# A change to a kernel

A Trainium2 kernel in raw Bass for eight cores. Each change is traced through the code before it is run; then its result is given, and at the end why.

## The kernel

This version passes the check below. Parts that the changes do not touch are left out, as marked.

~~~python
import math
import numpy as np
import concourse.bass as bass
import concourse.mybir as mybir
# ... lines 5 to 10 stand in the diff
NCORES = 8
BL = 2
T = 2048
D = 1024
EC = 8
H = 16
DH = 64
HFF = 4096
HC = HFF // 128
LN_EPS = 1e-5
SBUF_BASE = 18432
SBUF_LIMIT = 229376
class Arena:
    def __init__(self, nc):
# ... lines 25 to 31 stand in the diff
            raise RuntimeError(f"SBUF overflow at {name}: {self.off}")
        return t
def ap3(t, offset, pattern):
    return bass.AP(t, offset, pattern)
def chunk_view(h, s, t0, n):
    return h.ap()[s].rearrange("(c p) t -> p c t", p=128)[:, :, t0:t0 + n]
def ln_row_stats(e, st, src, w, n, mm, mm_val, var):
    e.wait_ge(mm, mm_val)
    e.tensor_scalar_mul(out=st[0:1, 0:2 * w], in0=src[0:1, 0:2 * w], scalar1=1.0 / n)
    e.drain()
    e.tensor_mul(out=st[0:1, 2 * w:3 * w], in0=st[0:1, 0:w], in1=st[0:1, 0:w])
    e.drain()
    e.tensor_sub(out=st[0:1, 2 * w:3 * w], in0=st[0:1, w:2 * w],
                 in1=st[0:1, 2 * w:3 * w]).then_inc(var, 1)
def ln_row_rstd(e, st, lnc, w, var, var_val, rstd):
    e.wait_ge(var, var_val)
    e.activation(out=st[0:1, 2 * w:3 * w], in_=st[0:1, 2 * w:3 * w], func=AF.Ln,
                 bias=lnc[0:1, 0:1])
    e.drain()
    e.activation(out=st[0:1, w:2 * w], in_=st[0:1, 2 * w:3 * w], func=AF.Exp,
                 scale=lnc[0:1, 1:2]).then_inc(rstd, 1)
def ln_bcast_out(e, mu, rs, bank, w, bc, bc_val, done):
    e.wait_ge(bc, bc_val)
    e.copy(out=mu[:, :], in_=bank[:, 0:w])
    e.copy(out=rs[:, :], in_=bank[:, w:2 * w]).then_inc(done, 1)
def phase1(nc, dr, pb):
    TT = 256
    NT = (T // TT) * BL
    sems = []
    def sem(name):
        sems.append(nc.alloc_semaphore(name))
        return sems[-1]
    A = Arena(nc)
# ... lines 65 to 70 left out
    xin = [A.alloc(f"p1_xin{i}", 128, EC * TT, F32) for i in range(2)]
    xb = A.alloc("p1_xb", 128, EC * TT, BF16)
    sqx = A.alloc("p1_sqx", 128, EC * TT, BF16)
    xln = A.alloc("p1_xln", 128, EC * TT, BF16)
# ... lines 75 to 83 left out
    s1 = A.alloc("p1_s1", 128, EC * TT, F32)
# ... lines 85 to 88 left out
    muB = A.alloc("p1_muB", 128, TT, F32)
    rstdB = A.alloc("p1_rstdB", 128, TT, F32)
    muB2 = A.alloc("p1_muB2", 128, TT, F32)
    rstdB2 = A.alloc("p1_rstdB2", 128, TT, F32)
    stat = A.alloc("p1_stat", 1, 4 * TT, F32)
    onesr = A.alloc("p1_onesr", 1, 128, F32)
    onesc = A.alloc("p1_onesc", 128, 1, BF16)
    lnc = A.alloc("p1_lnc", 1, 2, F32)
    cpp = [A.alloc(f"p1_cpp{s}", 128, EC, F32) for s in range(BL)]
    caa = [A.alloc(f"p1_caa{s}", 128, EC, F32) for s in range(BL)]
# ... lines 99 to 105 stand in the diff
    d_cp = [sem(f"p1_x_copied{i}") for i in range(2)]
    d_st = sem("p1_x1_stored")
    wexp = sem("p1_wdec_exp")
    init = sem("p1_init")
    xcast = sem("p1_x_cast")
    sq1 = sem("p1_sq1")
    mm1 = sem("p1_ln1_sums")
    var1 = sem("p1_ln1_var")
# ... lines 114 to 160 left out
    def v3(t):
        return ap3(t, 0, [[EC * TT, 128], [TT, EC], [1, TT]])
    def b3(t):
        return ap3(t, 0, [[TT, 128], [0, EC], [1, TT]])
# ... lines 165 to 168 left out
    def edge(t, a):
        return ap3(t, a, [[EC * (TT + 1), 128], [TT + 1, EC], [1, 1]])
    def col(t):
        return ap3(t, 0, [[EC, 128], [1, EC], [0, 1]])
# ... lines 173 to 175 left out
    def sync(e):
# ... lines 177 to 179 left out
        for i in range(NT):
            s, t0 = place(i)
            if i >= 2:
                e.wait_ge(d_cp[i % 2], 16 * (i // 2))
                e.wait_ge(xcast, i - 1)
                e.wait_ge(lnsub, i - 1)
            e.dma_start(out=v3(xin[i % 2]),
                        in_=chunk_view(dr["x0"], s, t0, TT)).then_inc(d_x[i % 2], 16)
        e.wait_ge(d_vec, 64)
        e.wait_ge(d_dec, 16)
# ... lines 190 to 197 stand in the diff
        def ln1_part(i):
            s, t0 = place(i)
            e.wait_ge(d_x[i % 2], 16 * (i // 2 + 1))
            e.dma_start(out=chunk_view(dr["x1"], s, t0, TT),
                        in_=v3(xin[i % 2])).then_inc(d_cp[i % 2], 16)
            e.wait_ge(xcast, i + 1)
            if i >= 1:
                e.wait_ge(xar, i)
            if i >= 3:
                e.wait_ge(mm2, i - 2)
            e.drain()
            e.tensor_mul(out=sqx[:, :], in0=xb[:, :], in1=xb[:, :]).then_inc(sq1, 1)
            e.wait_ge(dif, i + 1)
            if i == 0:
                e.wait_ge(d_vec, 64)
            e.tensor_tensor(out=v3(s3), in0=v3(s1), in1=cb3(tmv), op=ALU.mult)
            e.drain()
            if i >= 1:
                e.wait_ge(mv, 4 * i)
            e.tensor_add(out=xvb[:, :], in0=s3[:, :], in1=sqx[:, :]).then_inc(xav, 1)
        def out_part(i):
# ... lines 219 to 222 left out
            e.tensor_mul(out=sqx[:, :], in0=xb2[:, :], in1=xb2[:, :]).then_inc(sq2, 1)
            e.wait_ge(pomul, i + 1)
            e.wait_ge(d_cp[i % 2], 16 * (i // 2 + 1))
            e.dma_start(out=chunk_view(dr["x1"], s, t0, TT), in_=v3(s1),
                        accum_op=ALU.add).then_inc(d_st, 16)
        def wkv_part(i):
# ... lines 229 to 235 left out
            e.tensor_tensor(out=v3(s2), in0=v3(kbuf[i % 2]), in1=cb3(ufir),
                            op=ALU.add).then_inc(uk, 1)
            e.wait_ge(aact, i + 1)
            e.wait_ge(bsub, i + 1)
            e.tensor_tensor(out=v3(s3), in0=v3(s1), in1=pv3(bbx, 0),
                            op=ALU.mult).then_inc(den1, 1)
# ... lines 242 to 246 left out
            e.tensor_add(out=s1[:, :], in0=s1[:, :], in1=s2[:, :]).then_inc(num3, 1)
# ... lines 248 to 260 left out
        e.wait_ge(d_w, 64)
        e.wait_ge(d_st, 16 * NT)
    def vector(e):
# ... lines 264 to 275 left out
        def ln1_part(i):
# ... lines 277 to 279 left out
            e.wait_ge(d_x[i % 2], 16 * (i // 2 + 1))
# ... lines 281 to 285 left out
            e.tensor_tensor(out=v3(s1), in0=v3(xt), in1=b3(muB),
                            op=ALU.subtract).then_inc(lnsub, 1)
            e.drain()
            e.tensor_tensor(out=v3(xln), in0=v3(s1), in1=b3(rstdB),
                            op=ALU.mult).then_inc(lnmul, 1)
# ... lines 291 to 391 left out
        def ln1_part(i):
            s = i % 2
            e.wait_ge(d_x[i % 2], 16 * (i // 2 + 1))
            if i >= 1:
                e.wait_ge(mm1, i)
            e.copy(out=xb[:, :], in_=xin[i % 2][:, :]).then_inc(xcast, 1)
            ln_row_rstd(e, stat, lnc, TT, var1, i + 1, rstd1)
            if i >= 1:
                e.wait_ge(lnmul, i)
            ln_bcast_out(e, muB, rstdB, pb[4], TT, bc1, i + 1, mu1)
            e.wait_ge(mm1, i + 1)
            e.copy(out=ap3(sqx, 0, [[EC * TT, 128], [TT, EC], [1, 1]]),
                   in_=col(cxc[s])).then_inc(xx0, 1)
            e.wait_ge(lnmul, i + 1)
            e.drain()
            e.copy(out=ap3(sqx, 1, [[EC * TT, 128], [TT, EC], [1, TT - 1]]),
                   in_=ap3(xln, 0, [[EC * TT, 128], [TT, EC], [1, TT - 1]])).then_inc(xxs, 1)
# ... lines 409 to 453 left out
    def tensor(e):
        def sums(bank, src, sq, first, first_val, second, second_val, done):
            e.wait_ge(first, first_val)
            for c in range(EC):
                e.matmul(pb[bank][0:1, 0:TT], onesc[:, 0:1], src[:, c * TT:(c + 1) * TT],
                         start=(c == 0), stop=(c == EC - 1))
            e.wait_ge(second, second_val)
            for c in range(EC):
                ins = e.matmul(pb[bank][0:1, TT:2 * TT], onesc[:, 0:1],
                               sq[:, c * TT:(c + 1) * TT],
                               start=(c == 0), stop=(c == EC - 1))
            ins.then_inc(done, 1)
        def ln1_part(i):
            if i >= 1:
                e.wait_ge(mu1, i)
            sums(4, xb, sqx, xcast, i + 1, sq1, i + 1, mm1)
            e.wait_ge(rstd1, i + 1)
            e.matmul(pb[4][:, 0:2 * TT], onesr[0:1, :], stat[0:1, 0:2 * TT],
                     start=True, stop=True).then_inc(bc1, 1)
        def proj(i, w, src, banks, ready, out, mm, other):
            e.wait_ge(ready, i + 1)
            for dc in range(EC):
                g = dc // 2
                bank = pb[banks[g % 2]]
# ... lines 478 to 484 left out
                for ec in range(EC):
                    ins = e.matmul(bank[:, (dc % 2) * TT:(dc % 2 + 1) * TT],
# ... lines 487 to 489 left out
                if dc % 2 == 1:
                    ins.then_inc(mm, 1)
        def proj_part(i):
            if i == 0:
                e.wait_ge(d_w, 64)
# ... lines 495 to 497 left out
        def out_part(i):
            e.wait_ge(rw, i + 1)
            for cc in range(EC):
                if cc % 2 == 0 and (i > 0 or cc > 0):
                    e.wait_ge(eo, 4 * i + cc // 2)
                for dc in range(EC):
                    ins = e.matmul(pb[3][:, (cc % 2) * TT:(cc % 2 + 1) * TT],
# ... lines 505 to 507 left out
                if cc % 2 == 1:
                    ins.then_inc(mo, 1)
# ... lines 510 to 516 left out
        ln1_part(0)
        proj_part(0)
        ln1_part(1)
        for i in range(NT):
# ... lines 521 to 524 left out
            if i + 2 < NT:
                ln1_part(i + 2)
        out_part(NT - 1)
    with nc.Block() as block:
        block.sync(sync)
        block.gpsimd(gpsimd)
        block.vector(vector)
        block.scalar(scalar)
        block.tensor(tensor)
# ... lines 534 to 633 stand in the diff
                e.wait_ge(d_st[i % 2], 16 * (i // 2))
            e.dma_start(out=v3(xin[i % 2]),
# ... lines 636 to 887 stand in the diff
        block.vector(vector)
        block.scalar(scalar)
        block.tensor(tensor)
    nc.clear_and_free_semaphores(sems)
    nc.all_engine_barrier()
def ln_wide_vec(e, stat, bs, bq, mm, mm_val, var):
    e.wait_ge(mm, mm_val)
    e.tensor_scalar_mul(out=stat[0:1, 0:512], in0=bs[0:1, 0:512], scalar1=1.0 / D)
    e.tensor_scalar_mul(out=stat[0:1, 512:1024], in0=bq[0:1, 0:512], scalar1=1.0 / D)
    e.drain()
    e.tensor_mul(out=stat[0:1, 1024:1536], in0=stat[0:1, 0:512], in1=stat[0:1, 0:512])
    e.drain()
    e.tensor_sub(out=stat[0:1, 512:1024], in0=stat[0:1, 512:1024],
                 in1=stat[0:1, 1024:1536]).then_inc(var, 1)
def ln_wide_rstd(e, stat, lnc, var, var_val, rstd):
    e.wait_ge(var, var_val)
    e.activation(out=stat[0:1, 512:1024], in_=stat[0:1, 512:1024], func=AF.Ln,
                 bias=lnc[0:1, 0:1])
    e.drain()
    e.activation(out=stat[0:1, 1024:1536], in_=stat[0:1, 512:1024], func=AF.Exp,
                 scale=lnc[0:1, 1:2]).then_inc(rstd, 1)
def ln_wide_out(e, mu, rs, bm, br, bc, bc_val, done):
    e.wait_ge(bc, bc_val)
    e.copy(out=mu[:, :], in_=bm[:, :])
    e.copy(out=rs[:, :], in_=br[:, :]).then_inc(done, 1)
def ln_wide_sums(e, onesc, bs, bq, src, sq, ready, ready_val, sqd, sqd_val, done):
    e.wait_ge(ready, ready_val)
# ... lines 915 to 917 left out
    e.wait_ge(sqd, sqd_val)
    for c in range(EC):
        ins = e.matmul(bq[0:1, 0:512], onesc[:, 0:1], sq[:, c * 512:(c + 1) * 512],
                       start=(c == 0), stop=(c == EC - 1))
    ins.then_inc(done, 1)
def ln_wide_bcast(e, onesr, stat, bm, br, rstd, rstd_val, done):
    e.wait_ge(rstd, rstd_val)
    e.matmul(bm[:, :], onesr[0:1, :], stat[0:1, 0:512], start=True, stop=True)
    e.matmul(br[:, :], onesr[0:1, :], stat[0:1, 1024:1536],
             start=True, stop=True).then_inc(done, 1)
def phase3(nc, dr, pb):
    TT = 512
    NT = (BL * T) // TT
    NPR = H // 2
    sems = []
    def sem(name):
        sems.append(nc.alloc_semaphore(name))
        return sems[-1]
    A = Arena(nc)
# ... lines 937 to 939 left out
    xin = [A.alloc(f"p3_xin{i}", 128, EC * TT, F32) for i in range(2)]
    xb = A.alloc("p3_xb", 128, EC * TT, BF16)
    sqx = A.alloc("p3_sqx", 128, EC * TT, BF16)
    xln = A.alloc("p3_xln", 128, EC * TT, BF16)
    s1 = A.alloc("p3_s1", 128, EC * TT, F32)
    qstg = A.alloc("p3_qstg", 128, NPR * TT, BF16)
    kstg = A.alloc("p3_kstg", 128, NPR * TT, BF16)
    vstg = A.alloc("p3_vstg", 128, 4 * H * 65, BF16)
    muB = A.alloc("p3_muB", 128, TT, F32)
    rstdB = A.alloc("p3_rstdB", 128, TT, F32)
    stat = A.alloc("p3_stat", 1, 3 * TT, F32)
    onesr = A.alloc("p3_onesr", 1, 128, F32)
    onesc = A.alloc("p3_onesc", 128, 1, BF16)
    lnc = A.alloc("p3_lnc", 1, 2, F32)
    d_w = sem("p3_w_in")
    d_x = [sem(f"p3_x_in{i}") for i in range(2)]
    d_q = sem("p3_q_stored")
# ... lines 957 to 959 left out
    xcast = sem("p3_x_cast")
    xsq = sem("p3_x_sq")
    mm = sem("p3_ln_sums")
    var = sem("p3_ln_var")
    rstd = sem("p3_ln_rstd")
    bc = sem("p3_ln_bcast")
    mu = sem("p3_ln_mu_out")
    lnm = sem("p3_xln")
# ... lines 968 to 973 left out
    def v3(t, n=EC):
        return ap3(t, 0, [[EC * TT, 128], [TT, n], [1, TT]])
    def b3(t):
        return ap3(t, 0, [[TT, 128], [0, EC], [1, TT]])
# ... lines 978 to 1110 left out
def phase4(nc, dr, pb):
# ... lines 1112 to 1115 left out
    def sem(name):
        sems.append(nc.alloc_semaphore(name))
        return sems[-1]
    A = Arena(nc)
# ... lines 1120 to 1135 left out
    xb = A.alloc("p4_xb", 128, EC * QB, BF16)
    sqx = A.alloc("p4_sqx", 128, EC * QB, BF16)
    s1 = A.alloc("p4_s1", 128, EC * QB // 2, F32)
    muB = A.alloc("p4_muB", 128, QB, F32)
    rstdB = A.alloc("p4_rstdB", 128, QB, F32)
    stat = A.alloc("p4_stat", 1, 3 * QB, F32)
    onesr = A.alloc("p4_onesr", 1, 128, F32)
    onesrb = A.alloc("p4_onesrb", 1, 64, BF16)
    onesc = A.alloc("p4_onesc", 128, 1, BF16)
    lnc = A.alloc("p4_lnc", 1, 2, F32)
# ... lines 1146 to 1166 left out
    d_w = sem("p4_w_in")
    d_b = sem("p4_bias_in")
    d_v = sem("p4_v_in")
    d_q = sem("p4_q_in")
    d_x = sem("p4_x_in")
# ... lines 1172 to 1183 left out
    qmm = sem("p4_q_norm_mm")
# ... lines 1185 to 1200 left out
    sqd = [sem(f"p4_ln{j}_sq") for j in range(3)]
    mm = [sem(f"p4_ln{j}_sums") for j in range(3)]
    var = [sem(f"p4_ln{j}_var") for j in range(3)]
    rstd = [sem(f"p4_ln{j}_rstd") for j in range(3)]
    bc = [sem(f"p4_ln{j}_bcast") for j in range(3)]
    mu = [sem(f"p4_ln{j}_mu_out") for j in range(3)]
    rs1 = sem("p4_res1")
# ... lines 1208 to 1245 left out
    def v3(t):
        return ap3(t, 0, [[EC * QB, 128], [QB, EC], [1, QB]])
    def h3(t, off, n=EC):
        return ap3(t, off, [[n * QB, 128], [QB, 4], [1, QB]])
    def b3(t):
        return ap3(t, 0, [[QB, 128], [0, 4], [1, QB]])
# ... lines 1252 to 1325 left out
        for t, val in ((onesr, 1.0), (onesrb, 1.0), (ones64, 1.0), (onesc, 1.0), (i128, 1.0)):
# ... lines 1327 to 1434 left out
        def ln_rest(j, n):
            ln_wide_rstd(e, stat, lnc, var[j], n + 1, rstd[j])
            ln_wide_out(e, muB, rstdB, pb[6], pb[7], bc[j], n + 1, mu[j])
# ... lines 1438 to 1511 left out
    def tensor(e):
# ... lines 1513 to 1538 left out
        for n, (s, qb) in enumerate(blocks):
# ... lines 1540 to 1574 left out
            if n == 0:
                e.wait_ge(d_w, 80)
            e.wait_ge(ot, H * (n + 1))
            for ecc in range(EC):
                if ecc >= 2:
                    e.wait_ge(oe, EC * n + ecc - 1)
                for hdc in range(EC):
                    ins = e.matmul(pb[ecc % 2][:, 0:QB],
# ... lines 1583 to 1585 left out
                ins.then_inc(mop, 1)
            for j in range(2):
# ... lines 1588 to 1590 left out
                e.wait_ge(mu[j], n + 1)
            e.wait_ge(x3, n + 1)
            for ec in range(EC):
                ins = e.matmul(pb[5][0:8, 0:QB], rwt[:, ec * 8:(ec + 1) * 8],
                               x3ln[:, ec * QB:(ec + 1) * QB],
                               start=(ec == 0), stop=(ec == EC - 1))
            ins.then_inc(mro, 1)
            e.wait_ge(rle, n + 1)
            for j in range(4):
                ins = e.matmul(pb[6][:, j * 8:(j + 1) * 8], rlb[:, j * 128:(j + 1) * 128],
                               i128[0:8, 0:8], start=True, stop=True)
            ins.then_inc(mrt, 1)
# ... lines 1603 to 1606 left out
            for ec in range(EC):
                ins = e.matmul(pb[5][0:8, 0:QB], lab[:, ec * 8:(ec + 1) * 8],
                               x3ln[:, ec * QB:(ec + 1) * QB],
                               start=(ec == 0), stop=(ec == EC - 1))
            ins.then_inc(mmi, 1)
# ... lines 1612 to 1619 left out
            for oc in range(EC):
                if oc >= 2:
                    e.wait_ge(be, EC * n + oc - 1)
                for ec in range(EC):
                    ins = e.matmul(pb[2 + oc % 2][:, 0:QB],
# ... lines 1625 to 1627 left out
                ins.then_inc(mbs, 1)
# ... lines 1629 to 1634 left out
            ln_wide_sums(e, onesc, pb[6], pb[7], xb, sqx, cast[2], n + 1, sqd[2], n + 1, mm[2])
            ln_wide_bcast(e, onesr, stat, pb[6], pb[7], rstd[2], n + 1, bc[2])
            e.wait_ge(mu[2], n + 1)
# ... lines 1638 to 1645 left out
STREAMS = (
    ("x0", (BL, D, T), F32, "ExternalInput"),
    ("x1", (BL, D, T), F32, "Internal"),
    ("x2", (BL, D, T), F32, "Internal"),
    ("qh", (BL, H, DH, T), BF16, "Internal"),
# ... lines 1651 to 1658 stand in the diff
    ("tmk", (128, EC)), ("tmv", (128, EC)), ("tmr", (128, EC)), ("tdec", (128, EC)),
    ("tfir", (128, EC)), ("WfcT", (D, HFF)), ("WprT", (HFF, D)), ("lnw", (128, HC)),
    ("lnb", (128, HC)), ("wqr", (D, D)), ("wkr", (D, D)), ("wvr", (D, D)), ("woT", (D, D)),
    ("bwT", (D, D)), ("bb", (128, EC)), ("loraA", (D, 8)), ("loraB", (64, D)),
    ("rwT", (D, 8)), ("rb", (8, 1)),
)
def build_nc():
    nc = bass.Bass("TRN2", target_bir_lowering=False)
    dr = {}
    for name, shape, dt, kind in STREAMS:
# ... lines 1669 to 1675 stand in the diff
    phase3(nc, dr, pb)
    phase4(nc, dr, pb)
    return nc
def prep_weights(inputs):
# ... lines 1680 to 1686 left out
    w["WfcT"] = f(inputs["L0_ffn_W_fc"].T)
    w["WprT"] = f(inputs["L0_ffn_W_proj"].T)
    w["lnw"] = f(inputs["L0_ffn_ln_w"].reshape(HC, 128).T)
    w["lnb"] = f(inputs["L0_ffn_ln_b"].reshape(HC, 128).T)
    w["wqr"] = f(inputs["L1_attn_w_q"].reshape(D, D))
    w["wkr"] = f(inputs["L1_attn_w_k"].reshape(D, D))
    w["wvr"] = f(inputs["L1_attn_w_v"].reshape(D, D))
    w["woT"] = f(inputs["L1_attn_w_o"].reshape(D, D).T)
# ... lines 1695 to 1701 left out
def kernel(**inputs):
# ... lines 1703 to 1710 left out
    res = run_bass_kernel_spmd(nc, in_maps, core_ids=list(range(NCORES)))
    out = [np.transpose(res.results[c]["out"], (0, 2, 1)) for c in range(NCORES)]
    return np.concatenate(out, axis=0).astype(np.float32)
~~~

## The check

Each version is built for the chip and then run in the instruction-level simulator with its race detector on. The run must end, and the outputs must be finite and agree with the reference within bounds. A version can fail by a data race, a semaphore race, a deadlock, NaN or inf, wrong values, a read of memory that it has not written, or a refusal by the build. The simulator fills memory that was never written with NaN and refuses most reads of bytes that still belong to an earlier tile.

## Change 1, to the kernel above

~~~diff
--- before.py
+++ after.py
@@ -5,6 +5,7 @@
 from concourse.bass_utils import run_bass_kernel_spmd
 F32 = mybir.dt.float32
 BF16 = mybir.dt.bfloat16
+FP8 = mybir.dt.float8e4
 AF = mybir.ActivationFunctionType
 ALU = mybir.AluOpType
 AX = mybir.AxisListType
@@ -25,7 +26,7 @@
         self.nc = nc
         self.off = SBUF_BASE
     def alloc(self, name, parts, cols, dt):
-        nbytes = cols * (4 if dt == F32 else 2)
+        nbytes = cols * (4 if dt == F32 else 1 if dt == FP8 else 2)
         t = self.nc.alloc_sbuf_tensor_at(name, [parts, cols], dt, offset=self.off)
         self.off += (nbytes + 31) & ~31
         if self.off > SBUF_LIMIT:
@@ -99,7 +100,6 @@
     cbb = [A.alloc(f"p1_cbb{s}", 128, EC, F32) for s in range(BL)]
     cxc = [A.alloc(f"p1_cxc{s}", 128, EC, BF16) for s in range(BL)]
     d_w = sem("p1_w_in")
-    d_cast = dr["cast_sem"]
     d_vec = sem("p1_vec_in")
     d_dec = sem("p1_dec_in")
     d_x = [sem(f"p1_x_in{i}") for i in range(2)]
@@ -190,8 +190,6 @@
         for b in range(2):
             e.wait_ge(d_x[b], 16 * (NT // 2))
     def gpsimd(e):
-        e.dma_start(out=dr["WfcB16"].ap(), in_=dr["WfcT"].ap()).then_inc(d_cast, 16)
-        e.dma_start(out=dr["WprB16"].ap(), in_=dr["WprT"].ap()).then_inc(d_cast, 16)
         for k, h in (("wk", "WkT"), ("wv", "WvT"), ("wr", "WrT"), ("wo", "WoT")):
             e.dma_start(out=ap3(wt[k], 0, [[EC * 1024, 128], [1024, EC], [1, 1024]]),
                         in_=dr[h].ap().rearrange("(c p) d -> p c d", p=128)).then_inc(d_w, 16)
@@ -534,100 +532,105 @@
     nc.clear_and_free_semaphores(sems)
     nc.all_engine_barrier()
 def phase2(nc, dr, pb):
-    TT = 256
+    TT = 512
     NT = (BL * T) // TT
+    NP = HC // 2
     sems = []
     def sem(name):
         sems.append(nc.alloc_semaphore(name))
         return sems[-1]
     A = Arena(nc)
-    wfq = A.alloc("p2_wfq", 128, EC * HFF, BF16)
-    wpq = A.alloc("p2_wpq", 128, HC * D, BF16)
+    wfq = A.alloc("p2_wfq", 128, EC * HFF, FP8)
+    wpq = A.alloc("p2_wpq", 128, HC * D, FP8)
     lnw = A.alloc("p2_lnw", 128, HC, F32)
     lnb = A.alloc("p2_lnb", 128, HC, F32)
-    stat = A.alloc("p2_stat", 1, 6 * TT, F32)
-    onesr = A.alloc("p2_onesr", 1, 128, F32)
-    onesc = A.alloc("p2_onesc", 128, 1, BF16)
-    lnc = A.alloc("p2_lnc", 1, 2, F32)
-    thr = A.alloc("p2_thr", 128, 2, F32)
-    muB = A.alloc("p2_muB", 128, TT, F32)
-    rstdB = A.alloc("p2_rstdB", 128, TT, F32)
+    lnhl = A.alloc("p2_lnhl", 128, HC * 4, BF16)
+    nc1 = A.alloc("p2_nc1", 128, EC, F32)
+    c2 = A.alloc("p2_c2", 128, EC, F32)
+    c4 = A.alloc("p2_c4", 128, EC * 4, F32)
+    on1 = A.alloc("p2_ones_d", 128, 128, BF16)
+    onh = A.alloc("p2_ones_h", 128, 128, BF16)
+    onf = A.alloc("p2_ones_f", 128, 128, F32)
+    eps = A.alloc("p2_eps", 128, 1, F32)
+    wsum = A.alloc("p2_wsum", 128, 8, F32)
+    wtot = A.alloc("p2_wtot", 128, 1, F32)
+    thr = A.alloc("p2_thr", 128, 4, F32)
     tile_base = A.off
-    qstg = [A.alloc(f"p2_qstg{i}", 128, 4096, F32) for i in range(2)]
-    sgn = A.alloc("p2_sgn", 128, 4096, BF16)
-    bstg = [A.alloc(f"p2_bstg{i}", 128, 4096, BF16) for i in range(2)]
+    wst = [A.alloc(f"p2_wst{i}", 128, 4096, F32) for i in range(8)]
+    junk = A.alloc("p2_wlt", 128, 4096, BF16)
     A.off = tile_base
     xin = [A.alloc(f"p2_xin{i}", 128, EC * TT, F32) for i in range(2)]
     xb = A.alloc("p2_xb", 128, EC * TT, BF16)
     sqx = A.alloc("p2_sqx", 128, EC * TT, BF16)
     xln = A.alloc("p2_xln", 128, EC * TT, BF16)
     hb = A.alloc("p2_hb", 128, HC * TT, BF16)
-    m2 = A.off
-    h2b = A.alloc("p2_h2b", 128, HC * TT, BF16)
-    A.off = m2
-    xout = A.alloc("p2_xout", 128, EC * TT, F32)
-    A.off = m2 + HC * TT * 2
-    s1 = A.alloc("p2_s1", 128, EC * TT, F32)
+    h2 = [A.alloc(f"p2_h2_{i}", 128, 2 * TT, BF16) for i in range(4)]
+    zt = A.alloc("p2_z", 128, EC * TT, F32)
+    tmp = [A.alloc(f"p2_tmp{i}", 128, 2 * TT, F32) for i in range(2)]
+    var1 = A.alloc("p2_var1", 128, TT, F32)
+    rs1 = A.alloc("p2_rstd1", 128, TT, F32)
+    varh = A.alloc("p2_varh", 128, TT, F32)
+    sdh = A.alloc("p2_sdh", 128, TT, F32)
+    e2 = A.alloc("p2_e2", 128, TT, F32)
+    var3 = A.alloc("p2_var3", 128, TT, F32)
+    rs3 = A.alloc("p2_rstd3", 128, TT, F32)
+    ring = pb[0:4]
+    hm, hq = pb[4], pb[5]
+    sm, sq = pb[6], pb[7]
     d_ln = sem("p2_ln_in")
-    d_b = [sem(f"p2_b16_in{i}") for i in range(2)]
-    d_q = [sem(f"p2_w32_in{i}") for i in range(2)]
+    d_w = [sem(f"p2_w_in{i}") for i in range(8)]
     d_x = [sem(f"p2_x_in{i}") for i in range(2)]
     d_st = [sem(f"p2_x2_stored{i}") for i in range(2)]
     init = sem("p2_init")
-    qabs = sem("p2_w_abs")
-    qmm = sem("p2_w_sum")
-    qthr = sem("p2_w_thr")
-    qbc = sem("p2_w_thr_bcast")
-    qthro = sem("p2_w_thr_out")
-    tsg = sem("p2_w_sign")
-    tab = sem("p2_w_abs32")
-    tmq = sem("p2_w_ternary")
+    wabs = sem("p2_w_abs_sum")
+    wred = sem("p2_w_reduced")
+    wbc = sem("p2_w_total")
+    tern = sem("p2_w_ternary")
+    colmm = sem("p2_colsum_mm")
+    colok = sem("p2_colsums")
     xcast = sem("p2_x_cast")
-    sq1 = sem("p2_sq1")
-    lnm = sem("p2_xln")
+    s1mm = sem("p2_ln1_sums")
+    v1 = sem("p2_ln1_var")
+    r1 = sem("p2_ln1_rstd")
+    xl = sem("p2_xln")
     mfc = sem("p2_fc_mm")
     ge = sem("p2_gelu")
     hsq = sem("p2_h_sq")
-    ha = sem("p2_h_ln")
+    hsum = sem("p2_h_sums")
+    hsc = sem("p2_h_scaled")
+    vh = sem("p2_h_var")
+    sd = sem("p2_h_sd")
     mpj = sem("p2_proj_mm")
-    pe = sem("p2_proj_out")
-    ob = sem("p2_o_cast")
-    osq = sem("p2_o_sq")
-    om = sem("p2_o_sub")
-    rs = sem("p2_res")
-    mm = [sem(f"p2_ln{j}_sums") for j in range(3)]
-    var = [sem(f"p2_ln{j}_var") for j in range(3)]
-    rstd = [sem(f"p2_ln{j}_rstd") for j in range(3)]
-    bc = [sem(f"p2_ln{j}_bcast") for j in range(3)]
-    mu = [sem(f"p2_ln{j}_mu_out") for j in range(3)]
-    def v3(t, off=0, n=EC):
-        return ap3(t, off, [[n * TT, 128], [TT, EC], [1, TT]])
-    def b3(t):
-        return ap3(t, 0, [[TT, 128], [0, EC], [1, TT]])
+    zev = sem("p2_z_out")
+    zc = sem("p2_z")
+    zcast = sem("p2_z_cast")
+    s3mm = sem("p2_ln3_sums")
+    v3s = sem("p2_ln3_var")
+    r3 = sem("p2_ln3_rstd")
+    zsub = sem("p2_z_centered")
+    res = sem("p2_res")
+    def v3(t):
+        return ap3(t, 0, [[EC * TT, 128], [TT, EC], [1, TT]])
+    def part(t, c, n, w=EC):
+        return ap3(t, c * TT, [[w * TT, 128], [TT, n], [1, TT]])
+    def rep(t, n):
+        return ap3(t, 0, [[TT, 128], [0, n], [1, TT]])
     def place(i):
         s, tt = divmod(i, NT // BL)
         return s, tt * TT
-    mats = (("WfcT", "WfcB16", EC, HFF, wfq), ("WprT", "WprB16", HC, D, wpq))
-    first = (0, EC)
     def sync(e):
         e.dma_start(out=lnw[:, :], in_=dr["lnw"].ap()).then_inc(d_ln, 16)
         e.dma_start(out=lnb[:, :], in_=dr["lnb"].ap()).then_inc(d_ln, 16)
-        e.wait_ge(dr["cast_sem"], 32)
-        for m, (w32, w16, nt, cols, dest) in enumerate(mats):
-            for i in range(nt):
-                g = first[m] + i
-                if g >= 2:
-                    e.wait_ge(qmm, g - 1)
-                e.dma_start(out=bstg[g % 2][:, 0:cols],
-                            in_=dr[w16].ap()[128 * i:128 * (i + 1), :]).then_inc(d_b[g % 2], 16)
-            for i in range(nt):
-                g = first[m] + i
-                if g >= 2:
-                    e.wait_ge(tmq, g - 1)
-                e.dma_start(out=qstg[g % 2][:, 0:cols],
-                            in_=dr[w32].ap()[128 * i:128 * (i + 1), :]).then_inc(d_q[g % 2], 16)
-        e.wait_ge(tmq, EC + HC)
+        for p in range(8):
+            e.dma_start(out=wst[p][:, :],
+                        in_=dr["WfcT"].ap()[128 * p:128 * (p + 1), :]).then_inc(d_w[p], 16)
+        for p in range(8):
+            e.wait_ge(tern, p + 1)
+            e.dma_start(out=ap3(wst[p], 0, [[4096, 128], [D, 4], [1, D]]),
+                        in_=dr["WprT"].ap().rearrange("(c p) d -> p c d", p=128)
+                        [:, 4 * p:4 * p + 4, :]).then_inc(d_w[p], 16)
         e.wait_ge(d_ln, 32)
+        e.wait_ge(tern, 16)
         for i in range(NT):
             s, t0 = place(i)
             if i >= 2:
@@ -636,252 +639,290 @@
                         in_=chunk_view(dr["x1"], s, t0, TT)).then_inc(d_x[i % 2], 16)
         for b in range(2):
             e.wait_ge(d_x[b], 16 * (NT // 2))
-    def quant_scalar(e, m):
-        w32, w16, nt, cols, dest = mats[m]
-        for i in range(nt):
-            g = first[m] + i
-            e.wait_ge(d_b[g % 2], 16 * (g // 2 + 1))
-            e.activation(out=bstg[g % 2][:, 0:cols], in_=bstg[g % 2][:, 0:cols],
-                         func=AF.Abs).then_inc(qabs, 1)
-        e.wait_ge(qbc, m + 1)
-        e.copy(out=thr[:, 0:1], in_=pb[5][:, 0:1]).then_inc(qthro, 1)
-        for i in range(nt):
-            g = first[m] + i
-            e.wait_ge(d_q[g % 2], 16 * (g // 2 + 1))
-            if g >= 1:
-                e.wait_ge(tmq, g)
-            e.activation(out=sgn[:, 0:cols], in_=qstg[g % 2][:, 0:cols], func=AF.Sign)
-            e.drain()
-            e.activation(out=qstg[g % 2][:, 0:cols], in_=qstg[g % 2][:, 0:cols],
-                         func=AF.Abs).then_inc(tab, 1)
-    def quant_vector(e, m):
-        w32, w16, nt, cols, dest = mats[m]
-        n = nt * 128 * cols
-        e.wait_ge(qmm, first[m] + nt)
-        e.tensor_reduce(out=stat[0:1, 0:1], in_=pb[4][0:1, 0:512], axis=AX.X, op=ALU.add)
-        e.drain()
-        if m > 0:
-            e.wait_ge(qbc, m)
-        e.tensor_scalar(out=stat[0:1, 1:2], in0=stat[0:1, 0:1], scalar1=0.5 / n,
-                        scalar2=0.5e-6, op0=ALU.mult, op1=ALU.add).then_inc(qthr, 1)
-        e.wait_ge(qthro, m + 1)
-        for i in range(nt):
-            g = first[m] + i
-            e.wait_ge(tab, g + 1)
-            e.tensor_scalar(out=qstg[g % 2][:, 0:cols], in0=qstg[g % 2][:, 0:cols],
-                            scalar1=thr[:, 0:1], scalar2=None, op0=ALU.is_ge)
-            e.drain()
-            e.tensor_mul(out=dest[:, i * cols:(i + 1) * cols], in0=qstg[g % 2][:, 0:cols],
-                         in1=sgn[:, 0:cols]).then_inc(tmq, 1)
-    def quant_tensor(e, m):
-        w32, w16, nt, cols, dest = mats[m]
-        if m > 0:
-            e.wait_ge(qthr, m)
-        for i in range(nt):
-            g = first[m] + i
-            e.wait_ge(qabs, g + 1)
-            for j in range(cols // 512):
-                ins = e.matmul(pb[4][0:1, 0:512], onesc[:, 0:1],
-                               bstg[g % 2][:, 512 * j:512 * (j + 1)],
-                               start=(i == 0 and j == 0),
-                               stop=(i == nt - 1 and j == cols // 512 - 1))
-            ins.then_inc(qmm, 1)
-        e.wait_ge(qthr, m + 1)
-        if m > 0:
-            e.wait_ge(qthro, m)
-        e.matmul(pb[5][:, 0:1], onesr[0:1, :], stat[0:1, 1:2],
-                 start=True, stop=True).then_inc(qbc, 1)
     def gpsimd(e):
-        def square_in(i):
-            e.wait_ge(xcast, i + 1)
-            if i >= 2:
-                e.wait_ge(mm[2], i - 1)
-            elif i == 1:
-                e.wait_ge(mm[0], 1)
-            e.drain()
-            e.tensor_mul(out=sqx[:, :], in0=xb[:, :], in1=xb[:, :]).then_inc(sq1, 1)
-        e.wait_ge(tmq, EC + HC)
-        square_in(0)
-        square_in(1)
         for i in range(NT):
             s, t0 = place(i)
-            e.wait_ge(ge, 16 * (i + 1))
-            if i >= 1:
-                e.wait_ge(om, i)
-            e.tensor_mul(out=h2b[:, :], in0=hb[:, :], in1=hb[:, :]).then_inc(hsq, 1)
-            e.wait_ge(ob, i + 1)
-            e.wait_ge(mm[0], min(i + 2, NT))
-            e.drain()
-            e.tensor_mul(out=sqx[:, :], in0=xb[:, :], in1=xb[:, :]).then_inc(osq, 1)
-            e.wait_ge(rs, i + 1)
+            e.wait_ge(res, i + 1)
             e.dma_start(out=chunk_view(dr["x2"], s, t0, TT),
                         in_=v3(xin[i % 2])).then_inc(d_st[i % 2], 16)
-            if i + 2 < NT:
-                square_in(i + 2)
         for b in range(2):
             e.wait_ge(d_st[b], 16 * (NT // 2))
     def vector(e):
-        e.memset(onesr[:, :], 1.0)
-        e.memset(onesc[:, :], 1.0)
-        e.memset(lnc[0:1, 0:1], LN_EPS)
-        e.memset(lnc[0:1, 1:2], -0.5)
+        e.memset(on1[:, :], 1.0 / D)
+        e.memset(onh[:, :], 1.0 / HFF)
+        e.memset(onf[:, :], 1.0 / (D * HFF))
+        e.memset(eps[:, :], LN_EPS)
+        e.wait_ge(d_ln, 32)
+        for k, src in ((0, lnw), (2, lnb)):
+            hi = ap3(lnhl, k, [[HC * 4, 128], [4, HC]])
+            lo = ap3(lnhl, k + 1, [[HC * 4, 128], [4, HC]])
+            e.tensor_copy(out=hi, in_=src[:, :])
+            e.drain()
+            e.tensor_tensor(out=lo, in0=src[:, :], in1=hi, op=ALU.subtract)
         e.drain().then_inc(init, 1)
-        quant_vector(e, 0)
-        quant_vector(e, 1)
-        e.wait_ge(d_ln, 32)
-        def ln1_part(i):
-            ln_row_stats(e, stat, pb[4], TT, D, mm[0], i + 1, var[0])
-            e.wait_ge(d_x[i % 2], 16 * (i // 2 + 1))
-            e.wait_ge(mu[0], i + 1)
-            e.tensor_tensor(out=v3(s1), in0=v3(xin[i % 2]), in1=b3(muB), op=ALU.subtract)
-            e.drain()
-            e.tensor_tensor(out=v3(xln), in0=v3(s1), in1=b3(rstdB),
-                            op=ALU.mult).then_inc(lnm, 1)
-            e.drain()
-        ln1_part(0)
-        ln1_part(1)
+        for m, dest in ((0, wfq), (1, wpq)):
+            e.wait_ge(wabs, 8 * (m + 1))
+            e.tensor_reduce(out=wtot[:, :], in_=wsum[:, :], axis=AX.X, op=ALU.add).then_inc(wred, 1)
+            e.wait_ge(wbc, m + 1)
+            e.tensor_scalar(out=thr[:, 0:1], in0=pb[m][:, 0:1], scalar1=0.5, scalar2=0.5e-6,
+                            op0=ALU.mult, op1=ALU.add)
+            e.tensor_scalar(out=thr[:, 1:2], in0=pb[m][:, 0:1], scalar1=-0.5, scalar2=-0.5e-6,
+                            op0=ALU.mult, op1=ALU.add)
+            e.drain()
+            for p in range(8):
+                e.tensor_scalar(out=junk[:, :], in0=wst[p][:, :], scalar1=thr[:, 1:2],
+                                scalar2=None, op0=ALU.is_lt)
+                e.drain()
+                e.scalar_tensor_tensor(out=dest[:, 4096 * p:4096 * (p + 1)], in0=wst[p][:, :],
+                                       scalar=thr[:, 0:1], in1=junk[:, :], op0=ALU.is_gt,
+                                       op1=ALU.subtract, saturate=False).then_inc(tern, 1)
+                e.drain()
+        e.wait_ge(colmm, 1)
+        e.tensor_copy(out=c4[:, :], in_=pb[2][:, 0:4 * EC])
+        e.drain()
+        q4 = [ap3(c4, k, [[4 * EC, 128], [4, EC]]) for k in range(4)]
+        e.tensor_tensor(out=c2[:, :], in0=q4[2], in1=q4[3], op=ALU.add)
+        e.tensor_tensor(out=nc1[:, :], in0=q4[0], in1=q4[1], op=ALU.add)
+        e.drain()
+        e.tensor_scalar_mul(out=nc1[:, :], in0=nc1[:, :], scalar1=-1.0)
+        e.drain().then_inc(colok, 1)
+        def variance(mean, ex2, var, done):
+            e.tensor_copy(out=var[:, :], in_=mean[:, :])
+            e.drain()
+            e.tensor_tensor(out=var[:, :], in0=var[:, :], in1=mean[:, :], op=ALU.mult)
+            e.drain()
+            e.tensor_tensor(out=var[:, :], in0=ex2[:, :], in1=var[:, :],
+                            op=ALU.subtract).then_inc(done, 1)
+        def ln1(i):
+            xt = xin[i % 2]
+            e.wait_ge(r1, i + 1)
+            if i > 0:
+                e.wait_ge(mfc, HC * i)
+            for g in range(2):
+                for k in range(2):
+                    e.tensor_tensor(out=ap3(tmp[k], 0, [[2 * TT, 128], [TT, 2], [1, TT]]),
+                                    in0=part(xt, 4 * g + 2 * k, 2), in1=rep(sm, 2),
+                                    op=ALU.subtract)
+                e.drain()
+                for k in range(2):
+                    ins = e.tensor_tensor(out=part(xln, 4 * g + 2 * k, 2),
+                                          in0=ap3(tmp[k], 0, [[2 * TT, 128], [TT, 2], [1, TT]]),
+                                          in1=rep(rs1, 2), op=ALU.mult)
+                e.drain()
+            ins.then_inc(xl, 1)
+        def ln3_var(i):
+            e.wait_ge(s3mm, i + 1)
+            e.tensor_scalar(out=e2[:, :], in0=varh[:, :], scalar1=LN_EPS, scalar2=LN_EPS,
+                            op0=ALU.add, op1=ALU.mult)
+            e.tensor_copy(out=var3[:, :], in_=sm[:, :])
+            e.drain()
+            e.tensor_tensor(out=var3[:, :], in0=var3[:, :], in1=sm[:, :], op=ALU.mult)
+            e.drain()
+            e.tensor_tensor(out=var3[:, :], in0=e2[:, :], in1=var3[:, :], op=ALU.subtract)
+            e.drain()
+            e.tensor_tensor(out=var3[:, :], in0=sq[:, :], in1=var3[:, :],
+                            op=ALU.add).then_inc(v3s, 1)
+        def ln3_step(i, k):
+            if k < 2:
+                e.tensor_tensor(out=part(zt, 4 * k, 4), in0=part(zt, 4 * k, 4), in1=rep(sm, 4),
+                                op=ALU.subtract).then_inc(zsub, 1)
+            elif k < 4:
+                if k == 2:
+                    e.drain()
+                    e.wait_ge(r3, i + 1)
+                e.tensor_tensor(out=part(zt, 4 * (k - 2), 4), in0=part(zt, 4 * (k - 2), 4),
+                                in1=rep(rs3, 4), op=ALU.mult)
+            else:
+                if k == 4:
+                    e.drain()
+                xt = xin[i % 2]
+                ins = e.tensor_tensor(out=part(xt, 4 * (k - 4), 4), in0=part(xt, 4 * (k - 4), 4),
+                                      in1=part(zt, 4 * (k - 4), 4), op=ALU.add)
+                if k == 5:
+                    ins.then_inc(res, 1)
+        def square(i, p):
+            e.wait_ge(ge, HC * i + 2 * p + 2)
+            if NP * i + p >= 4:
+                e.wait_ge(hsum, NP * i + p - 3)
+            e.tensor_tensor(out=h2[p % 4][:, :], in0=hb[:, 2 * p * TT:(2 * p + 2) * TT],
+                            in1=hb[:, 2 * p * TT:(2 * p + 2) * TT],
+                            op=ALU.mult).then_inc(hsq, 1)
+        def scale(i, p):
+            e.wait_ge(hsum, NP * i + p + 1)
+            for c in (2 * p, 2 * p + 1):
+                e.tensor_scalar_mul(out=hb[:, c * TT:(c + 1) * TT], in0=hb[:, c * TT:(c + 1) * TT],
+                                    scalar1=lnw[:, c:c + 1]).then_inc(hsc, 1)
+        def proj_out(i):
+            e.wait_ge(sd, i + 1)
+            for dc in range(EC):
+                e.wait_ge(mpj, EC * i + dc + 1)
+                e.scalar_tensor_tensor(out=zt[:, dc * TT:(dc + 1) * TT], in0=sdh[:, :],
+                                       scalar=c2[:, dc:dc + 1], in1=ring[dc % 4][:, :],
+                                       op0=ALU.mult, op1=ALU.add).then_inc(zev, 1)
+                e.drain()
+                e.scalar_tensor_tensor(out=zt[:, dc * TT:(dc + 1) * TT], in0=hm[:, :],
+                                       scalar=nc1[:, dc:dc + 1], in1=zt[:, dc * TT:(dc + 1) * TT],
+                                       op0=ALU.mult, op1=ALU.add).then_inc(zc, 1)
+        e.wait_ge(s1mm, 1)
+        variance(sm, sq, var1, v1)
+        e.wait_ge(d_x[0], 16)
+        ln1(0)
         for i in range(NT):
-            ln_row_stats(e, stat, pb[4], TT, HFF, mm[1], i + 1, var[1])
-            e.wait_ge(mu[1], i + 1)
-            e.wait_ge(hsq, i + 1)
-            for g in range(4):
-                e.tensor_tensor(out=v3(s1), in0=v3(hb, g * 8 * TT, HC), in1=b3(muB),
-                                op=ALU.subtract)
-                e.drain()
-                e.tensor_tensor(out=v3(s1), in0=v3(s1), in1=b3(rstdB), op=ALU.mult)
-                e.drain()
-                for j in range(8):
-                    hc = g * 8 + j
-                    e.tensor_scalar(out=hb[:, hc * TT:(hc + 1) * TT],
-                                    in0=s1[:, j * TT:(j + 1) * TT],
-                                    scalar1=lnw[:, hc:hc + 1], scalar2=lnb[:, hc:hc + 1],
-                                    op0=ALU.mult, op1=ALU.add).then_inc(ha, 1)
-                e.drain()
-            ln_row_stats(e, stat, pb[4], TT, D, mm[2], i + 1, var[2])
-            e.wait_ge(mu[2], i + 1)
-            e.tensor_tensor(out=v3(s1), in0=v3(xout), in1=b3(muB),
-                            op=ALU.subtract).then_inc(om, 1)
-            e.drain()
-            e.tensor_tensor(out=v3(s1), in0=v3(s1), in1=b3(rstdB), op=ALU.mult)
-            e.drain()
-            xt = xin[i % 2]
-            e.tensor_add(out=xt[:, :], in0=xt[:, :], in1=s1[:, :]).then_inc(rs, 1)
-            e.drain()
-            if i + 2 < NT:
-                ln1_part(i + 2)
+            for p in range(NP + 2):
+                if p < NP:
+                    square(i, p)
+                if p >= 2:
+                    scale(i, p - 2)
+                if i > 0:
+                    if p == 4:
+                        ln3_var(i - 1)
+                    elif 5 <= p < 11:
+                        ln3_step(i - 1, p - 5)
+            variance(hm, hq, varh, vh)
+            if i + 1 < NT:
+                e.wait_ge(s1mm, i + 2)
+                variance(sm, sq, var1, v1)
+                e.wait_ge(d_x[(i + 1) % 2], 16 * ((i + 1) // 2 + 1))
+                ln1(i + 1)
+            proj_out(i)
+        ln3_var(NT - 1)
+        for k in range(6):
+            ln3_step(NT - 1, k)
     def scalar(e):
         e.wait_ge(init, 1)
-        quant_scalar(e, 0)
-        quant_scalar(e, 1)
-        e.wait_ge(tmq, EC + HC)
-        def ln_rest(j, i):
-            ln_row_rstd(e, stat, lnc, TT, var[j], i + 1, rstd[j])
-            ln_bcast_out(e, muB, rstdB, pb[5], TT, bc[j], i + 1, mu[j])
-        def ln1_part(i):
-            e.wait_ge(d_x[i % 2], 16 * (i // 2 + 1))
-            if i >= 2:
-                e.wait_ge(osq, i - 1)
-                e.wait_ge(mm[2], i - 1)
-            elif i == 1:
-                e.wait_ge(sq1, 1)
-                e.wait_ge(mm[0], 1)
-            e.copy(out=xb[:, :], in_=xin[i % 2][:, :]).then_inc(xcast, 1)
-            if i == 1:
-                e.wait_ge(lnm, 1)
-            ln_rest(0, i)
-        def fc_part(i):
-            for g in range(16):
-                e.wait_ge(mfc, 16 * i + g + 1)
-                e.activation(out=hb[:, 2 * g * TT:(2 * g + 2) * TT], in_=pb[g % 2][:, :],
+        for m in range(2):
+            if m > 0:
+                e.wait_ge(wred, m)
+            for p in range(8):
+                e.wait_ge(d_w[p], 16 * (m + 1))
+                e.activation(out=ap3(wpq, 0, [[HC * D, 128], [1, 4096]]), in_=wst[p][:, :],
+                             func=AF.Abs, accum_out=wsum[:, p:p + 1],
+                             saturate=False).then_inc(wabs, 1)
+                e.drain()
+        def cast_in(i, c):
+            e.copy(out=part(xb, c, 2), in_=part(xin[i % 2], c, 2))
+            ins = e.activation(out=part(sqx, c, 2), in_=part(xin[i % 2], c, 2), func=AF.Square)
+            if c == EC - 2:
+                ins.then_inc(xcast, 1)
+        def rstd(var, var_sem, val, out, done):
+            e.wait_ge(var_sem, val)
+            e.activation(out=out[:, :], in_=var[:, :], func=AF.Ln, bias=eps[:, 0:1])
+            e.drain()
+            e.activation(out=out[:, :], in_=out[:, :], func=AF.Exp,
+                         scale=-0.5).then_inc(done, 1)
+        e.wait_ge(d_x[0], 16)
+        for c in range(0, EC, 2):
+            cast_in(0, c)
+        rstd(var1, v1, 1, rs1, r1)
+        for i in range(NT):
+            for c in range(HC):
+                e.wait_ge(mfc, HC * i + c + 1)
+                e.activation(out=hb[:, c * TT:(c + 1) * TT], in_=ring[c % 4][:, :],
                              func=AF.Gelu).then_inc(ge, 1)
-        ln1_part(0)
-        fc_part(0)
-        ln1_part(1)
-        for i in range(NT):
+                if i > 0 and c == 10:
+                    e.wait_ge(v3s, i)
+                    e.activation(out=rs3[:, :], in_=var3[:, :], func=AF.Ln)
+                    e.drain()
+                    e.activation(out=rs3[:, :], in_=rs3[:, :], func=AF.Exp,
+                                 scale=-0.5).then_inc(r3, 1)
+            e.wait_ge(vh, i + 1)
+            e.activation(out=sdh[:, :], in_=varh[:, :], func=AF.Ln, bias=eps[:, 0:1])
+            e.drain()
+            e.activation(out=sdh[:, :], in_=sdh[:, :], func=AF.Exp, scale=0.5).then_inc(sd, 1)
             if i + 1 < NT:
-                e.wait_ge(lnm, i + 2)
-            ln_rest(1, i)
-            for g in range(4):
-                e.wait_ge(mpj, 4 * i + g + 1)
-                e.wait_ge(hsq, i + 1)
-                e.wait_ge(mm[1], i + 1)
-                e.copy(out=xout[:, 2 * g * TT:(2 * g + 2) * TT],
-                       in_=pb[2 + g % 2][:, :]).then_inc(pe, 1)
-            e.drain()
-            e.wait_ge(sq1, min(i + 2, NT))
-            e.wait_ge(mm[0], min(i + 2, NT))
-            e.copy(out=xb[:, :], in_=xout[:, :]).then_inc(ob, 1)
-            ln_rest(2, i)
-            if i + 1 < NT:
-                fc_part(i + 1)
-            if i + 2 < NT:
-                ln1_part(i + 2)
+                e.wait_ge(d_x[(i + 1) % 2], 16 * ((i + 1) // 2 + 1))
+                for c in range(0, EC, 2):
+                    cast_in(i + 1, c)
+                rstd(var1, v1, i + 2, rs1, r1)
+            for dc in range(EC):
+                e.wait_ge(zc, EC * i + dc + 1)
+                e.copy(out=xb[:, dc * TT:(dc + 1) * TT], in_=zt[:, dc * TT:(dc + 1) * TT])
+                e.activation(out=sqx[:, dc * TT:(dc + 1) * TT], in_=zt[:, dc * TT:(dc + 1) * TT],
+                             func=AF.Square).then_inc(zcast, 1)
+        e.wait_ge(v3s, NT)
+        e.activation(out=rs3[:, :], in_=var3[:, :], func=AF.Ln)
+        e.drain()
+        e.activation(out=rs3[:, :], in_=rs3[:, :], func=AF.Exp, scale=-0.5).then_inc(r3, 1)
     def tensor(e):
         e.wait_ge(init, 1)
-        quant_tensor(e, 0)
-        quant_tensor(e, 1)
-        e.wait_ge(tmq, EC + HC)
-        e.wait_ge(qthro, 2)
-        def ln_sums(j, i, src, sq, n, ready, ready_val, sqd, sqd_val):
-            e.wait_ge(ready, ready_val)
-            for c in range(n):
-                e.matmul(pb[4][0:1, 0:TT], onesc[:, 0:1], src[:, c * TT:(c + 1) * TT],
-                         start=(c == 0), stop=(c == n - 1))
-            e.wait_ge(sqd, sqd_val)
-            for c in range(n):
-                ins = e.matmul(pb[4][0:1, TT:2 * TT], onesc[:, 0:1], sq[:, c * TT:(c + 1) * TT],
-                               start=(c == 0), stop=(c == n - 1))
-            ins.then_inc(mm[j], 1)
-            e.wait_ge(rstd[j], i + 1)
-            e.matmul(pb[5][:, 0:2 * TT], onesr[0:1, :], stat[0:1, 0:2 * TT],
-                     start=True, stop=True).then_inc(bc[j], 1)
-        def ln1_part(i):
+        for m in range(2):
+            e.wait_ge(wred, m + 1)
+            e.matmul(pb[m][:, 0:1], onf[:, :], wtot[:, 0:1], start=True,
+                     stop=True).then_inc(wbc, 1)
+        e.wait_ge(tern, 16)
+        for dc in range(EC):
+            for hc in range(HC):
+                ins = e.matmul(pb[2][:, 4 * dc:4 * dc + 4],
+                               wpq[:, hc * D + dc * 128: hc * D + dc * 128 + 128],
+                               lnhl[:, 4 * hc:4 * hc + 4], start=(hc == 0), stop=(hc == HC - 1))
+        ins.then_inc(colmm, 1)
+        def sums(done):
+            for bank, src in ((sm, xb), (sq, sqx)):
+                for c in range(EC):
+                    ins = e.matmul(bank[:, :], on1[:, :], src[:, c * TT:(c + 1) * TT],
+                                   start=(c == 0), stop=(c == EC - 1))
+            ins.then_inc(done, 1)
+        def ln1_sums(i):
+            e.wait_ge(xcast, i + 1)
             if i >= 2:
-                e.wait_ge(var[2], i - 1)
-                e.wait_ge(mu[2], i - 1)
+                e.wait_ge(zsub, 2 * (i - 1))
             elif i == 1:
-                e.wait_ge(var[0], 1)
-                e.wait_ge(mu[0], 1)
-            ln_sums(0, i, xb, sqx, EC, xcast, i + 1, sq1, i + 1)
-        def fc_part(i):
-            e.wait_ge(lnm, i + 1)
-            for hc in range(HC):
-                if hc % 2 == 0 and (i > 0 or hc >= 4):
-                    e.wait_ge(ge, 16 * i + hc // 2 - 1)
-                for ec in range(EC):
-                    ins = e.matmul(pb[(hc // 2) % 2][:, (hc % 2) * TT:(hc % 2 + 1) * TT],
-                                   wfq[:, ec * HFF + hc * 128: ec * HFF + hc * 128 + 128],
-                                   xln[:, ec * TT:(ec + 1) * TT],
-                                   start=(ec == 0), stop=(ec == EC - 1))
-                if hc % 2 == 1:
-                    ins.then_inc(mfc, 1)
-        ln1_part(0)
-        fc_part(0)
-        ln1_part(1)
+                e.wait_ge(xl, 1)
+            sums(s1mm)
+        def ln3_sums(i):
+            e.wait_ge(zcast, EC * (i + 1))
+            if i + 1 < NT:
+                e.wait_ge(xl, i + 2)
+            sums(s3mm)
+        def h_sums(i, p):
+            e.wait_ge(ge, HC * i + 2 * p + 2)
+            for c in (2 * p, 2 * p + 1):
+                e.matmul(hm[:, :], onh[:, :], hb[:, c * TT:(c + 1) * TT],
+                         start=(c == 0), stop=(c == HC - 1))
+            e.wait_ge(hsq, NP * i + p + 1)
+            for k in range(2):
+                ins = e.matmul(hq[:, :], onh[:, :], h2[p % 4][:, k * TT:(k + 1) * TT],
+                               start=(p == 0 and k == 0), stop=(p == NP - 1 and k == 1))
+            ins.then_inc(hsum, 1)
+        ln1_sums(0)
+        e.wait_ge(colok, 1)
         for i in range(NT):
-            j = min(i + 1, NT - 1)
-            e.wait_ge(var[0], j + 1)
-            e.wait_ge(mu[0], j + 1)
-            ln_sums(1, i, hb, h2b, HC, ge, 16 * (i + 1), hsq, i + 1)
+            e.wait_ge(xl, i + 1)
+            for p in range(NP + 2):
+                if p < NP:
+                    for c in (2 * p, 2 * p + 1):
+                        if c >= 4:
+                            e.wait_ge(ge, HC * i + c - 3)
+                        elif i > 0:
+                            e.wait_ge(zev, EC * (i - 1) + c + 5)
+                        for ec in range(EC):
+                            ins = e.matmul(ring[c % 4][:, :],
+                                           wfq[:, ec * HFF + c * 128: ec * HFF + c * 128 + 128],
+                                           xln[:, ec * TT:(ec + 1) * TT],
+                                           start=(ec == 0), stop=(ec == EC - 1))
+                        ins.then_inc(mfc, 1)
+                if p >= 2:
+                    if p == 2 and i > 0:
+                        e.wait_ge(zc, EC * i)
+                    h_sums(i, p - 2)
+                if p == 3 and i > 0:
+                    ln3_sums(i - 1)
             for dc in range(EC):
-                if dc % 2 == 0 and (i > 0 or dc >= 4):
-                    e.wait_ge(pe, 4 * i + dc // 2 - 1)
+                if dc < 4:
+                    e.wait_ge(ge, HC * i + 29 + dc)
+                else:
+                    e.wait_ge(zev, EC * i + dc - 3)
                 for hc in range(HC):
                     if dc == 0:
-                        e.wait_ge(ha, HC * i + hc + 1)
-                    ins = e.matmul(pb[2 + (dc // 2) % 2][:, (dc % 2) * TT:(dc % 2 + 1) * TT],
+                        e.wait_ge(hsc, HC * i + hc + 1)
+                    ins = e.matmul(ring[dc % 4][:, :],
                                    wpq[:, hc * D + dc * 128: hc * D + dc * 128 + 128],
                                    hb[:, hc * TT:(hc + 1) * TT],
                                    start=(hc == 0), stop=(hc == HC - 1))
-                if dc % 2 == 1:
-                    ins.then_inc(mpj, 1)
-            e.wait_ge(var[1], i + 1)
-            e.wait_ge(mu[1], i + 1)
-            ln_sums(2, i, xb, sqx, EC, ob, i + 1, osq, i + 1)
-            if i + 1 < NT:
-                fc_part(i + 1)
-            if i + 2 < NT:
-                ln1_part(i + 2)
+                ins.then_inc(mpj, 1)
+                if dc == 1 and i + 1 < NT:
+                    ln1_sums(i + 1)
+        ln3_sums(NT - 1)
     with nc.Block() as block:
         block.sync(sync)
         block.gpsimd(gpsimd)
@@ -1651,8 +1692,6 @@
     ("kh", (BL, H, DH, T), BF16, "Internal"),
     ("vh", (BL, T // 128, 128, H * 65), BF16, "Internal"),
     ("out", (BL, D, T), F32, "ExternalOutput"),
-    ("WfcB16", (D, HFF), BF16, "Internal"),
-    ("WprB16", (HFF, D), BF16, "Internal"),
 )
 WEIGHTS = (
     ("WkT", (D, D)), ("WvT", (D, D)), ("WrT", (D, D)), ("WoT", (D, D)),
@@ -1669,7 +1708,6 @@
         dr[name] = nc.dram_tensor(name, list(shape), dt, kind=kind)
     for name, shape in WEIGHTS:
         dr[name] = nc.dram_tensor(name, list(shape), F32, kind="ExternalInput")
-    dr["cast_sem"] = nc.alloc_semaphore("w16_cast")
     pb = [nc.alloc_psum_tensor(f"pb{i}", [128, 512], F32) for i in range(8)]
     phase1(nc, dr, pb)
     phase2(nc, dr, pb)
~~~

### Trace

Step 1, the hunks in order.
- Import and `Arena.alloc`: adds `FP8`, one byte per element.
- Phase 1: drops `d_cast` and the two gpsimd DMAs into `WfcB16` and `WprB16`.
- Phase 2 set-up: TT 512, so NT = 8 and NP = 16; ternary weights in FP8; staging `wst[0..7]` and `junk` aliased with the tile buffers; banks `ring`=pb[0:4], hm/hq=pb[4]/pb[5], sm/sq=pb[6]/pb[7]; a new set of semaphores.
- Phase 2 bodies: sync loads the weights whole; scalar sums absolute values; vector ternarises; the hidden LN is folded into the projection; gpsimd only stores.
- Tables: `WfcB16`, `WprB16` and `cast_sem` removed.

Step 2, removed names. The old phase 2 waited with `e.wait_ge(dr["cast_sem"], 32)`, and that line goes too. No printed line still names `cast_sem`, `d_cast` or the B16 tensors.

Step 3, space in bytes. The fixed part is 32768+32768 for weights plus 1856 of small tiles, so `tile_base` = 18432+67392 = 85824. Staging adds 8·16384+8192 = 139264, giving 225088, 4288 under 229376. Working tiles add 32768 (xin), 24576 (xb, sqx, xln), 32768 (hb), 8192 (h2), 16384 (zt), 8192 (tmp) and 7·2048 = 14336, which is 137216, giving 223040. Both fit.

Step 4, can a working tile overwrite staging still being read? Sync runs `e.wait_ge(tern, 16)` before the first `xin` load. Scalar first writes `xb` after `e.wait_ge(d_x[0], 16)`, hence after tern 16. Vector's own tiles follow its own drained loop. The aliasing is ordered.

Step 5, weights. `wst[p]` is reloaded after `tern` p+1, which vector raises after both its reads; scalar's earlier read is covered, because vector waited `wabs` 8. At m=1 scalar waits `wred` 1 before rewriting `wsum`, and d_w[p] 32 before reading. Its throwaway output goes into `wpq` columns 0..4095 while vector fills `wfq`; vector writes `wpq` only after `wabs` 16. Next, `wtot` is rewritten after `wbc` 1, so the m=0 matmul has read it. The value (w>thr)−(w<−thr) is −1, 0 or 1, exact in FP8. Threshold: onf = 1/(D·HFF) over 128 partitions gives the mean, then 0.5 and 0.5e-6 as before.

Layout: WfcT piece p lands at 4096p = ec·HFF. WprT piece p holds chunks 4p..4p+3, at hc·D. Both match the matmul slices.

Is FP8 stationary data beside bf16 moving data legal? The Trainium skill gives fp8 as running at bf16 rate without DoubleRow, but does not say whether the two may be mixed. `saturate=False` is likewise a builder matter. Both remain as residual risk.

Step 6, column sums. Eight groups share pb[2], each with its own start. A start clears only written-bits over the bank, as the Trainium skill's PSUM page states, and each group finishes before the next starts, so earlier columns keep their data. `c4` splits as hi/lo of lnw and hi/lo of lnb; `nc1` = −Σ W·lnw and `c2` = Σ W·lnb.

Step 7, algebra. z = W(h·w) + sd·c2 − mu·c1 equals sd times the old projection output. The old last LN then needs rstd = (var(z)+eps·sd²)^−½. `e2` = (varh+eps)·eps is that term, and var3 = sq + (e2 − mean²). Its Ln needs no bias. `varh` still belongs to tile i−1 when `ln3_var(i-1)` runs at p=4 of tile i, since `variance(hm, ...)` comes after the p loop.

Step 8, ring counts. Up-projection c≥4 waits `ge` HC·i+c−3, the eviction of c−4. Down-projection dc=0 waits HC·i+29, that is c=28; dc=3 waits +32. dc=4 waits `zev` EC·i+1. Next tile c=0 waits `zev` EC·(i−1)+5, the read of dc=4; c=3 waits +8. All exact.

Step 9, hm and hq. The group starts at p=2 after `zc` EC·i for i>0, so vector has finished reading hm. `variance` runs after `scale(i,15)`, which waited `hsum` 16(i+1). No bank overlap.

Step 10, sm and sq alternate between LN1 and LN3. i=0: ln1_sums(0), variance, ln1(0), xl=1. After dc=1, ln1_sums(1) waits xcast 2 and xl 1. Tile 1, p=3: ln3_sums(0) waits zcast 8 and xl 2, after ln1(1)'s reads. ln1_sums(2) waits zsub 2. Does zsub 2 cover the sq read in `ln3_var`? VectorE is in order, and xcast 3 also comes after scalar waited v3s 1, which is raised by that very read. Tile 7: no ln1_sums; the trailing ln3_sums(7) waits zcast 64. Closed.

Step 11, xb and sqx. cast_in(i+1) follows v3s i, hence s3mm i. The zcast writes follow v1 i+2, hence s1mm i+2; in the last tile v3s 7 was already awaited at c=10.

Step 12, hb, h2 and xln. `scale(p)` waits `hsum` for p, which TensorE raises after its `hsq` wait for `square(p)`. h2 slot p%4 waits hsum NP·i+p−3, which is use p−4. The next GELU waits `mfc`, issued behind the whole projection on TensorE. ln1(i) waits `mfc` HC·i before overwriting xln.

Step 13, same-engine hazards. Are the new dependent vector pairs separated? `variance`, tmp to xln, zt in place, and ln3 steps 1→2 and 3→4 all have `e.drain()` between. Scalar Ln to Exp has one too. `res` rides on step 5 only, with step 4 earlier on a strict FIFO queue.

Step 14, deadlock. Vector at i=1, p=4 needs ge 42 (c=9); scalar stops for v3s only at c=10. ln3_var(0) needs s3mm 1, from tensor p=3, which needs only zcast and xl already given. Step 2 at p=7 needs r3, after c=10. At the tile end: vh → sd and xcast → ln1_sums → v1 → r1 → xl, while tensor waits at dc=4 for zev from `proj_out`, which comes after ln1. The d_x for tile i+1 needs d_st of tile i−1, whose `res` came at p=10. No cycle.

Step 15, operand legality. `proj_out` has one PSUM input per instruction (ring, then hm). `variance` copies the mean first, so no instruction takes two PSUM inputs, which the skill's PSUM page warns reads zeros. gpsimd touches no PSUM. Matmul outputs are 512 fp32, one bank.

Step 16, weighing. No fault found. The riskiest access is the shared sm/sq pair, closed by `e.wait_ge(zsub, 2 * (i - 1))` and `e.wait_ge(xl, i + 2)`. What remains is builder acceptance of the FP8 operands and arguments, and rounding of h·w in bf16, comparable with the former rounding. The forecast is a pass.

Verdict before the run: it passes the check (chance of passing: 80 in 100).

### Result

The version passed the check. It also gave the right result on a Trainium2 chip.

## Why change 1 passed

A near version deadlocked:

~~~text
DeadlockException: Deadlock detected!
simulate(): machine quiescent with 5 timeline(s) still parked — deadlock:
  Core 0: PL waits for DVE, DVE waits for ACT, ACT waits for SP, SP waits for PL.
  Core 0: PL is stuck at I-8988 (EventSemaphore, just before kernel.py:646): p2_res (Sem140) is 0 and must be >= 1. DVE I-9364 (TensorTensor, kernel.py:739) would add 1, but comes 37 instructions after I-9327, where DVE is stuck; 7 more instructions would add to it.
[cut]
~~~

From that version to this one:

~~~diff
--- before.py
+++ after.py
@@ -775,8 +775,8 @@
                     scale(i, p - 2)
                 if i > 0:
-                    if p == 5:
+                    if p == 4:
                         ln3_var(i - 1)
-                    elif 7 <= p < 13:
-                        ln3_step(i - 1, p - 7)
+                    elif 5 <= p < 11:
+                        ln3_step(i - 1, p - 5)
             variance(hm, hq, varh, vh)
             if i + 1 < NT:
@@ -820,5 +820,5 @@
                 e.activation(out=hb[:, c * TT:(c + 1) * TT], in_=ring[c % 4][:, :],
                              func=AF.Gelu).then_inc(ge, 1)
-                if i > 0 and c == 12:
+                if i > 0 and c == 10:
                     e.wait_ge(v3s, i)
                     e.activation(out=rs3[:, :], in_=var3[:, :], func=AF.Ln)
@@ -826,10 +826,4 @@
                     e.activation(out=rs3[:, :], in_=rs3[:, :], func=AF.Exp,
                                  scale=-0.5).then_inc(r3, 1)
-                if i + 1 < NT and c in (16, 18, 20, 22):
-                    if c == 16:
-                        e.wait_ge(d_x[(i + 1) % 2], 16 * ((i + 1) // 2 + 1))
-                        if i > 0:
-                            e.wait_ge(s3mm, i)
-                    cast_in(i + 1, c - 16)
             e.wait_ge(vh, i + 1)
             e.activation(out=sdh[:, :], in_=varh[:, :], func=AF.Ln, bias=eps[:, 0:1])
@@ -837,4 +831,7 @@
             e.activation(out=sdh[:, :], in_=sdh[:, :], func=AF.Exp, scale=0.5).then_inc(sd, 1)
             if i + 1 < NT:
+                e.wait_ge(d_x[(i + 1) % 2], 16 * ((i + 1) // 2 + 1))
+                for c in range(0, EC, 2):
+                    cast_in(i + 1, c)
                 rstd(var1, v1, i + 2, rs1, r1)
             for dc in range(EC):
@@ -911,6 +908,4 @@
                 if p == 3 and i > 0:
                     ln3_sums(i - 1)
-                if p == 14 and i + 1 < NT:
-                    ln1_sums(i + 1)
             for dc in range(EC):
                 if dc < 4:
@@ -926,4 +921,6 @@
                                    start=(hc == 0), stop=(hc == HC - 1))
                 ins.then_inc(mpj, 1)
+                if dc == 1 and i + 1 < NT:
+                    ln1_sums(i + 1)
         ln3_sums(NT - 1)
     with nc.Block() as block:
~~~

The riskiest place is ScalarE's wait for the next input tile. `d_x` for tile i+1 needs the sync reload. The reload needs the gpsimd store of tile i−1, and that store needs `res`, which VectorE raises during tile i at p=10. `square(i, 10)` waits `ge` 32i+22, so ScalarE must not block on `d_x` before that GELU.

The near version blocked there. It waited `d_x` inside the GELU loop at c=16. At i=1 that wants `d_x[0]` at 32, with `ge` at 49. `square(1, 8)` wants 50, while `res` for tile 0 was only due at p=12. The message gives this ring: PL waits for DVE, DVE for ACT, ACT for SP, SP for PL, with `p2_res` at 0. Counting the near version's vector instructions, with each drain and wait as one, the `ge` wait at p=8 lies 37 before the `res` add, exactly I-9327 to I-9364.

Now `e.wait_ge(d_x[(i + 1) % 2], 16 * ((i + 1) // 2 + 1))` stands after the GELU loop and the `vh` wait, so all 32 GELUs of the tile have been issued and `res` precedes it. Moving `res` from p=12 to p=10 alone would not have sufficed, since p=10 wants `ge` 54 (not run). The rule comes from the code's waits; the message confirms the ring.

The trace in hindsight. Step 14 decided it: "The d_x for tile i+1 needs d_st of tile i−1, whose `res` came at p=10" closes the very ring that the near version fell into. One clause there is false: tensor p=3 "needs only zcast and xl". At i=1, before `ln3_sums(0)`, TensorE also waits `ge` 36 and `hsq` 18. Both are met before VectorE and ScalarE block, so the conclusion stands.

Step 16 ranked the shared sm/sq pair first, though the tighter place was the `d_x` wait. The doubts about FP8 beside bf16 and `saturate=False`, which rested on no page, are settled by the build, and for the chip by the correct chip result. Step 15's "Matmul outputs are 512 fp32" is too wide: in the set-up, the threshold matmuls write one column and the column-sum matmuls four. Each still stays in one bank. The space sums recount correctly.

To carry over. When an engine's prefetch wait is placed inside a loop that feeds other engines, follow the buffer's release back to its signal and check that the signal needs no later trip of that same loop.
